# A change to a kernel

A Trainium2 kernel in Tile for eight cores. Each change is traced through the code before it is run; then its result is given, and at the end why.

## The inputs

From the reference program:

~~~python
kernel_name = 'mk_xattn_ffn_d1_seqx_r4_0d354f'
~~~

The reference program's inputs, by name, type and shape, before any split over the cores:

~~~text
x: bfloat16 [4, 512, 256]
ctx_1024: bfloat16 [4, 512, 256]
mask_Bx1x1xS2_ff0: bfloat16 [4, 1, 1, 512]
L0_xattn_W_Q: bfloat16 [16, 256, 64]
L0_xattn_W_K: bfloat16 [16, 256, 64]
L0_xattn_W_V: bfloat16 [16, 256, 64]
L0_xattn_W_O: bfloat16 [16, 64, 256]
L0_xattn_b_Q: bfloat16 [16, 64]
L0_xattn_b_K: bfloat16 [16, 64]
L0_xattn_b_V: bfloat16 [16, 64]
L0_xattn_b_O: bfloat16 [256]
L0_ffn_shared_w1: bfloat16 [512, 256]
L0_ffn_shared_w2: bfloat16 [256, 512]
L0_ffn_expert_w1: bfloat16 [8, 512, 256]
L0_ffn_expert_w2: bfloat16 [8, 256, 512]
L0_ffn_router_w: bfloat16 [8, 256]
L0_ffn_ln_gamma: bfloat16 [256]
L0_ffn_ln_beta: bfloat16 [256]
~~~

## The kernel

This version passes the check below.

~~~python
import concourse.bass as bass
from concourse import mybir
from concourse.libnrt import logical_to_physical_core_id, PhysicalAddress
from concourse.masks import make_identity
from concourse.replica_groups import get_dma_mask_from_physical
F32 = mybir.dt.float32
BF16 = mybir.dt.bfloat16
ACT = mybir.ActivationFunctionType
ALU = mybir.AluOpType
AX = mybir.AxisListType
ALL = ("core_a", "core_b", "hbm")
GROUPS = [list(range(8))]
EPS = 1e-5
SHIFT = 20.0
BIG = 1e30
R_LO, R_HI = 1e-30, 1e18
WARM = (2, 4, 4)
DEPTH = 5
EXPERTS = (1, 2, 3, 4, 5, 6, 7, 0, 8)
def input_shard_spec():
    spec = {
        "x": (("core_a", "core_b"), None, None),
        "ctx_1024": (("core_a", "core_b"), None, None),
        "mask_Bx1x1xS2_ff0": (("core_a", "core_b"), None, None, None),
        "L0_ffn_shared_w1": (ALL, None),
        "L0_ffn_shared_w2": (ALL, None),
        "L0_ffn_expert_w1": (ALL, None, None),
        "L0_ffn_expert_w2": (ALL, None, None),
    }
    for c in "QKVO":
        spec["L0_xattn_W_" + c] = ("hbm", None, None)
    for c in "QKV":
        spec["L0_xattn_b_" + c] = ("hbm", None)
    return spec
def to_rank(arm, dst):
    r = arm.logical % 8
    pa = PhysicalAddress.from_phys(
        logical_to_physical_core_id(arm.logical - r + dst, arm.node_id_4, trn_type="TRN2"), node_id=arm.node_id_4)
    return dict(pid=pa.pnc, routing_id=pa.rid, dma_engine_mask=get_dma_mask_from_physical(arm.pa.phys, pa.phys))
def engines_to(arm, src, dst):
    base = arm.logical - arm.logical % 8
    phys = [logical_to_physical_core_id(base + c, arm.node_id_4, trn_type="TRN2") for c in (src, dst)]
    return bin(get_dma_mask_from_physical(*phys)).count("1")
def kernel(tc, ins, outs):
    nc = tc.nc
    x, ctx, amask = ins["x"], ins["ctx_1024"], ins["mask_Bx1x1xS2_ff0"]
    wq, wk, wv, wo = (ins["L0_xattn_W_" + c] for c in "QKVO")
    bq, bk, bv, bo = (ins["L0_xattn_b_" + c] for c in "QKVO")
    sw1, sw2 = ins["L0_ffn_shared_w1"], ins["L0_ffn_shared_w2"]
    ew1, ew2 = ins["L0_ffn_expert_w1"], ins["L0_ffn_expert_w2"]
    rw, gam, bet = ins["L0_ffn_router_w"], ins["L0_ffn_ln_gamma"], ins["L0_ffn_ln_beta"]
    out = outs[0]
    V, S, T, G = nc.vector, nc.scalar, nc.tensor, nc.gpsimd
    cp_cm = tc.sbuf_pool(name="const", bufs=1)
    wp_cm = tc.sbuf_pool(name="work", bufs=2)
    psw_cm = tc.psum_pool(name="psw", bufs=2)
    pss_cm = tc.psum_pool(name="pss", bufs=4)
    with cp_cm as cp, wp_cm as wp, psw_cm as psw, pss_cm as pss:
        w1all = cp.tile([128, 8, 1024], BF16, name="w1all")
        w2all = cp.tile([128, 8, 1152], BF16, name="w2all")
        wsh1 = cp.tile([128, 2, 512], BF16, name="wsh1")
        recv = cp.tile([128, 2, 256], BF16, name="recv")
        every = [cp.tile([128, 8, 256], BF16, name=f"every{t}") for t in range(2)]
        oks = cp.tile([128, 8, 16], BF16, name="oks")
        recv8 = cp.tile([128, 8, 512], BF16, name="recv8")
        every8 = [cp.tile([128, 8, 256], BF16, name=f"every8{t}") for t in range(2)]
        with tc.collective(
            replica_groups=GROUPS,
            shared_outs=[w1all[:], w2all[:], wsh1[:], recv[:], every[0][:], every[1][:], oks[:], recv8[:], every8[0][:], every8[1][:]],
            sems=10,
        ) as cc:
            s_w, s_w2, s_ws, s_x, s_y0, s_y1, s_f, s_x2, s_y2, s_y3 = cc.sems
            ET = mybir.EngineType
            order = tc.manual_schedule(engines={ET.PE, ET.Activation, ET.DVE, ET.Pool})
            order.__enter__()
            par_v = nc.vector.partition_id() % 2
            q = nc.sync
            ctx_t = cp.tile([128, 4, 256], BF16, name="ctx_t")
            x_t = cp.tile([128, 2, 2, 256], BF16, name="x_t")
            wk_t = cp.tile([128, 2, 512], BF16, name="wk_t")
            wq_t = cp.tile([128, 2, 512], BF16, name="wq_t")
            wv_t = cp.tile([128, 2, 512], BF16, name="wv_t")
            rows = cp.tile([12, 128], BF16, name="rows")
            w1n = cp.tile([128, 4, 256], BF16, name="w1n")
            w2n = cp.tile([128, 3, 512], BF16, name="w2n")
            bv_t = cp.tile([128, 512], BF16, name="bv_t")
            wo_t = cp.tile([128, 4, 256], BF16, name="wo_t")
            bo_t = cp.tile([128, 256], BF16, name="bo_t")
            rows2 = cp.tile([20, 128], BF16, name="rows2")
            def load_w(dst, src, j):
                q.dma_start(
                    dst[:, j, :].rearrange("p (h d) -> p h d", d=64),
                    src.rearrange("h (j p) d -> j p h d", j=2)[j],
                )
            q.dma_start(ctx_t[:], ctx[0].rearrange("(k p) m -> p k m", p=128))
            S.dma_start(x_t[:], x[0].rearrange("(t p two) m -> p t two m", t=2, two=2))
            for i, b in enumerate((bk, bq)):
                q.dma_start(rows[4 * i:4 * i + 4, :], b.rearrange("(c a) d -> c (a d)", a=2))
            q.dma_start(rows[8:12, :], amask[0, 0].rearrange("a (c p) -> (a c) p", p=128))
            q.dma_start(w1n[:], ew1[0].rearrange("(k p) m -> p k m", p=128))
            ones = cp.tile([128, 128], BF16, name="ones")
            V.memset(ones[:], 1.0)
            wrm = cp.tile([128, 512], BF16, name="wrm")
            V.memset(wrm[:], 0.0)
            lt2 = cp.tile([128, 128, 2], BF16, name="lt2")
            V.memset(lt2[:], -BIG)
            V.memset(w2n[:, 2, :], 0.0)
            V.memset(bv_t[:], 0.0)
            for w, src in ((wk_t, wk), (wq_t, wq)):
                for j in range(2):
                    load_w(w, src, j)
            q.dma_start(w2n[:, 0:2, :], ew2[0].rearrange("(k p) m -> p k m", p=128))
            q.dma_start(w2n[0:64, 2, 0:256], sw1[:, :])
            q.dma_start(w2n[64:96, 2, :], sw2[:, :])
            for j in range(2):
                load_w(wv_t, wv, j)
            q.dma_start(bv_t[0:1, :], bv.rearrange("h d -> (h d)").unsqueeze(0))
            q.dma_start(wo_t[:], wo.rearrange("h d m -> (h d) m").rearrange("(c p) m -> p c m", p=128))
            q.dma_start(bo_t[:], bo[:].unsqueeze(0).to_broadcast([128, 256]))
            q.dma_start(rows2[0:2, :], gam.rearrange("(c p) -> c p", p=128))
            q.dma_start(rows2[2:4, :], bet.rearrange("(c p) -> c p", p=128))
            q.dma_start(rows2[4:20, :], rw.rearrange("e (c p) -> (e c) p", p=128))
            S.preload_act_table(ACT.Exp)
            ident = cp.tile([128, 128], BF16, name="ident")
            make_identity(nc, ident[:])
            nshift = cp.tile([128, 1], F32, name="nshift")
            V.memset(nshift[:], -SHIFT)
            id2 = cp.tile([128, 2, 64], BF16, name="id2")
            V.memset(id2[:], 1.0)
            mhalf = cp.tile([128, 4], F32, name="mhalf")
            V.memset(mhalf[:], -0.5)
            iw = cp.tile([128, 3], F32, name="iw")
            V.memset(iw[:], 1.0 / 512)
            V.memset(iw[0:64, 2:3], 1.0 / 256)
            pT0 = [cp.tile([128, 4, 256], BF16, name=f"pT0{i}") for i in range(2)]
            pT1 = [cp.tile([128, 4, 512], BF16, name=f"pT1{i}") for i in range(4)]
            for p in pT0 + pT1:
                V.memset(p[:, :, 0:64], 0.0)
            for h in range(2):
                sl = slice(64 * h, 64 * h + 64)
                G.affine_select(
                    out=lt2[sl], in_=lt2[sl], compare_op=ALU.is_ge, fill=0.0, base=-1,
                    pattern=[[1, 128], [-1, 2]], channel_multiplier=-2,
                )
            for h in range(2):
                sl = slice(64 * h, 64 * h + 64)
                G.affine_select(
                    out=id2[sl], in_=id2[sl], compare_op=ALU.is_equal, fill=0.0, base=0,
                    pattern=[[0, 2], [1, 64]], channel_multiplier=-1,
                )
            par_g = nc.gpsimd.partition_id() % 2
            desc = cp.tile([128, 8], F32, name="desc")
            G.iota(desc[:], pattern=[[-1, 8]], base=8, channel_multiplier=0, allow_small_or_imprecise_dtypes=True)
            cT = cp.tile([128, 2, 512], BF16, name="cT")
            def rstd(dst, ve):
                G.tensor_tensor(dst, ve, mhalf[:, 0:ve.shape[1]], op=ALU.pow)
            st1 = cp.tile([128, 4, 6], F32, name="st1")
            mv1 = cp.tile([128, 4, 2], F32, name="mv1")
            ve1 = cp.tile([128, 4], F32, name="ve1")
            r1 = cp.tile([128, 4], F32, name="r1")
            xn = cp.tile([128, 4, 256], BF16, name="xn")
            xT = cp.tile([128, 2, 512], BF16, name="xT")
            rl_t = cp.tile([128, 36], F32, name="rl")
            rl = rl_t[:, 0:32].rearrange("p (s t h) -> p s t h", s=2, t=2)
            vec = cp.tile([128, 12], F32, name="vec")
            em = cp.tile([128, 4], F32, name="em")
            KT = cp.tile([128, 4, 512], BF16, name="KT")
            QT = cp.tile([128, 4, 512], BF16, name="QT")
            Va = cp.tile([128, 4, 8, 65], BF16, name="Va")
            def proj_mm(w, rhs, c):
                ps = pss.tile([128, 512], F32, tag="s", name="ps_p")
                for j in range(2):
                    T.matmul(ps[:], w[:, j, 128 * c:128 * c + 128], rhs[:, j, :], start=(j == 0), stop=(j == 1))
                return ps
            def proj_ev(eng, dst, ps, c, vcol):
                src = ps[:]
                if eng is V:
                    V.tensor_scalar(dst[:, c, :], src, vec[:, vcol + c:vcol + c + 1], None, op0=ALU.add)
                else:
                    S.activation(dst[:, c, :], src, ACT.Identity, bias=vec[:, vcol + c:vcol + c + 1])
            snd = cp.tile([128, 2304], BF16, name="snd")
            junk = cp.tile([128, 512], BF16, name="junk")
            sc1 = cp.tile([128, 4], F32, name="sc1")
            hs1 = cp.tile([128, 2, 4], F32, name="hs1")
            sc2 = cp.tile([128, 3], F32, name="sc2")
            hs2 = cp.tile([128, 2, 3], F32, name="hs2")
            qa1 = cp.tile([128, 4, 256], BF16, name="qa1")
            qb1 = cp.tile([128, 4, 256], BF16, name="qb1")
            qa2 = cp.tile([128, 3, 512], BF16, name="qa2")
            qb2 = cp.tile([128, 3, 512], BF16, name="qb2")
            def q_abs(src, sc, ii, w):
                for i in ii:
                    S.activation(junk[:, 0:w], src[:, i, :], ACT.Abs, accum_out=sc[:, i:i + 1])
            def q_scale(sc, hs, w):
                if w == 512:
                    V.tensor_tensor(sc[:], sc[:], iw[:], op=ALU.mult)
                    V.tensor_scalar(sc[:], sc[:], 1e-5, None, op0=ALU.max)
                else:
                    V.tensor_scalar(sc[:], sc[:], 1.0 / w, 1e-5, op0=ALU.mult, op1=ALU.max)
                V.tensor_scalar(hs[:, 0], sc[:], 0.5, None, op0=ALU.mult)
                V.tensor_scalar(hs[:, 1], sc[:], -0.5, None, op0=ALU.mult)
            def q_cmp(src, sc, hs, a, b, i, sub=G):
                V.tensor_scalar(a[:, i, :], src[:, i, :], hs[:, 0, i:i + 1], sc[:, i:i + 1], op0=ALU.is_gt, op1=ALU.mult)
                V.tensor_scalar(b[:, i, :], src[:, i, :], hs[:, 1, i:i + 1], sc[:, i:i + 1], op0=ALU.is_lt, op1=ALU.mult)
                sub.tensor_tensor(a[:, i, :], a[:, i, :], b[:, i, :], op=ALU.subtract)
            def w1_t():
                ps = pss.tile([128, 1024], BF16, tag="s", name="ps_w1")
                for d in range(2):
                    for f in range(4):
                        T.transpose(ps[:, d * 512 + f * 128: d * 512 + (f + 1) * 128], qa1[:, f, d * 128:(d + 1) * 128], ident[:])
                V.tensor_copy(snd[:, 0:1024], ps[:])
            def w2_t():
                ps = pss.tile([128, 1024], BF16, tag="s", name="ps_w2")
                for f in range(4):
                    for d in range(2):
                        T.transpose(ps[:, f * 256 + d * 128: f * 256 + (d + 1) * 128], qa2[:, d, f * 128:(f + 1) * 128], ident[:])
                V.tensor_copy(snd[:, 1024:2048], ps[:])
            def ws_t():
                ps = pss.tile([128, 256], BF16, tag="s", name="ps_sh")
                for d in range(2):
                    T.transpose(ps[:, 128 + d * 64:128 + (d + 1) * 64], qa2[0:64, 2, d * 128:(d + 1) * 128], ident[0:64, 0:64])
                for f in range(4):
                    T.transpose(ps[:, f * 32:(f + 1) * 32], qa2[64:96, 2, f * 128:(f + 1) * 128], ident[64:96, 64:96])
                V.tensor_copy(snd[:, 2048:2304], ps[:])
            def send_w1():
                inc = cc.remote_dma_broadcast_einops(w1all[:], snd[:, 0:1024], remote_sem=s_w, repeat="R p f -> S p R f")
                cc.wait_inc(s_w, inc, acquire=[w1all[:]])
            def send_w2():
                inc = cc.remote_dma_broadcast_einops(w2all[:], snd[:, 1024:2176], remote_sem=s_w2, repeat="R p f -> S p R f")
                cc.wait_inc(s_w2, inc, acquire=[w2all[:]])
                inc = cc.remote_dma_broadcast_einops(
                    wsh1[:], snd[:, 2176:2304].rearrange("p (d f) -> p d f", d=2), remote_sem=s_ws, repeat="R p d f -> S p d (R f)")
                cc.wait_inc(s_ws, inc, acquire=[wsh1[:]])
            ltri = cp.tile([128, 2, 128], BF16, name="ltri")
            z = cp.tile([128, 2, 2, 8, 64], BF16, name="z")
            KB = (((1, 64, 64), (0, 128, 128)), ((3, 64, 64), (2, 128, 128), (1, 256, 128), (0, 384, 128)))
            SB = (((1, 0, 64), (0, 64, 128), (0, 128, 192)), ((3, 0, 64), (2, 64, 128), (2, 128, 192), (1, 192, 320), (0, 320, 448)))
            last_exp = [None]
            def scores(s, t, q, pT, prs):
                qe = 256 * s + 128 * (t + 1)
                for pr in prs:
                    c = 2 * q + pr
                    if t == 1 or pr == 0:
                        ps = psw.tile([128, 2, 512], F32, tag="w", name="ps_s")
                    base = 192 * pr if t == 0 else 0
                    for a in range(2):
                        T.matmul(
                            ps[:, a, base:base + 128], ltri[64 * a:64 * a + 64, s, :],
                            id2[64 * a:64 * a + 64].rearrange("p b i -> p (b i)"), start=(base == 0), stop=False)
                    for k, lo, hi in SB[t]:
                        for a in range(2):
                            T.matmul(
                                ps[:, a, base + lo:base + hi],
                                KT[64 * a:64 * a + 64, c, k * 128:(k + 1) * 128],
                                QT[64 * a:64 * a + 64, c, qe - (hi - lo) if hi != 128 else qe - 128:qe if hi != 128 else qe - 64],
                                start=False, stop=(k == 0 and hi != 128 and (t == 1 or pr == 1)))
                    if t == 1:
                        S.activation(pT[:, 2 * pr:2 * pr + 2, 64:512], ps[:, :, 0:448], ACT.Exp, bias=nshift[:, 0:1], scale=0.125)
                if t == 0:
                    S.activation(
                        pT[:, :, 64:256].rearrange("p (r a) q -> p a r q", a=2),
                        ps[:, :, 0:384].rearrange("p a (r q) -> p a r q", r=2),
                        ACT.Exp, bias=nshift[:, 0:1], scale=0.125)
            def values(s, t, q, pT):
                po = pss.tile([128, 4, 65], F32, tag="s", name="ps_o")
                for i in range(4):
                    for bi, (k, o, n) in enumerate(KB[t]):
                        o = o + n - 128
                        T.matmul(po[:, i, :], pT[:, i, o:o + 128], Va[:, k, 4 * q + i, :], start=(bi == 0), stop=(bi == len(KB[t]) - 1))
                r = rl[:, s, t, 4 * q:4 * q + 4]
                V.reciprocal(r, po[:, :, 64])
                V.tensor_tensor(z[:, s, t, 4 * q:4 * q + 4, :], po[:, :, 0:64], r.unsqueeze(2).to_broadcast([128, 4, 64]), op=ALU.mult)
            zT = cp.tile([128, 2, 2, 4, 128], BF16, name="zT")
            xb = cp.tile([128, 2, 256], F32, name="xb")
            spart = cp.tile([128, 2, 256], BF16, name="spart")
            x1 = cp.tile([128, 2, 256], F32, name="x1")
            def z_t(s, t, ev=V.tensor_copy):
                ps = pss.tile([128, 4, 128], BF16, tag="s", name="ps_z")
                for c in range(4):
                    T.transpose(ps[:, c, :], z[:, s, t, 2 * c:2 * c + 2, :], ident[:])
                ev(zT[:, s, t], ps[:])
            def wo_mm(s, t, ev=V.tensor_copy):
                po = pss.tile([128, 256], F32, tag="s", name="ps_wo")
                for c in range(4):
                    T.matmul(po[:], zT[:, s, t, c, :], wo_t[:, c, :], start=(c == 0), stop=(c == 3))
                if s == 0:
                    ev(spart[:, t, :], po[:])
                else:
                    V.tensor_tensor(x1[:, t, :], po[:], xb[:, t, :], op=ALU.add)
            vec2 = cp.tile([128, 4], F32, name="vec2")
            rwT = cp.tile([128, 16], BF16, name="rwT")
            hT = cp.tile([128, 2, 2, 128], BF16, name="hT")
            gate = cp.tile([128, 2, 8], F32, name="gate")
            def ln2(t):
                st = wp.tile([128, 6], F32, name="st")
                mv = wp.tile([128, 2], F32, name="mv")
                ve = wp.tile([128, 1], F32, name="ve")
                r2 = wp.tile([128, 1], F32, name="r2")
                V.bn_stats(st[:], x1[:, t, :])
                V.bn_aggr(mv[:], st[:])
                V.tensor_scalar(ve[:], mv[:, 1:2], 1.0 + EPS, EPS * EPS, op0=ALU.mult, op1=ALU.add)
                rstd(r2[:], ve[:])
                return mv, r2
            def ln2_b(t, mv, r2):
                hn = wp.tile([128, 256], BF16, name="hn")
                V.tensor_scalar(hn[:], x1[:, t, :], mv[:, 0:1], r2[:, 0:1], op0=ALU.subtract, op1=ALU.mult)
                return hn
            def ffn_in(t, hn):
                ps = pss.tile([128, 2, 128], BF16, tag="s", name="ps_h")
                for d in range(2):
                    T.transpose(ps[:, d, :], hn[:, d * 128:(d + 1) * 128], ident[:])
                for d in range(2):
                    V.tensor_scalar(hT[:, t, d, :], ps[:, d, :], vec2[:, d:d + 1], vec2[:, 2 + d:3 + d], op0=ALU.mult, op1=ALU.add)
            def route(t):
                pl = pss.tile([128, 8], F32, tag="s", name="ps_l")
                for d in range(2):
                    T.matmul(pl[:], hT[:, t, d, :], rwT[:, bass.ds(d, 8, 2)], start=(d == 0), stop=(d == 1))
                mx = wp.tile([128, 1], F32, name="mx")
                dl = wp.tile([128, 8], F32, name="dl")
                th = wp.tile([128, 8], F32, name="th")
                sm = wp.tile([128, 1], F32, name="sm")
                oh = wp.tile([128, 8], F32, name="oh")
                mo = wp.tile([128, 1], F32, name="mo")
                V.tensor_reduce(mx[:], pl[:], axis=AX.X, op=ALU.max)
                V.tensor_scalar(dl[:], pl[:], mx[:, 0:1], None, op0=ALU.subtract)
                S.activation(th[:], dl[:], ACT.Tanh, scale=0.5)
                V.scalar_tensor_tensor(oh[:], dl[:], 0.0, desc[:], op0=ALU.is_ge, op1=ALU.mult)
                V.tensor_reduce(mo[:], oh[:], axis=AX.X, op=ALU.max)
                V.tensor_scalar(oh[:], oh[:], mo[:, 0:1], None, op0=ALU.is_equal)
                V.tensor_scalar(th[:], th[:], -0.5, 0.5, op0=ALU.mult, op1=ALU.add)
                V.reciprocal(th[:], th[:])
                V.tensor_reduce(sm[:], th[:], axis=AX.X, op=ALU.add)
                V.tensor_scalar(sm[:], sm[:], -8.0, None, op0=ALU.add)
                V.reciprocal(sm[:], sm[:])
                V.tensor_scalar(gate[:, t, :], oh[:], sm[:, 0:1], None, op0=ALU.mult)
            yb = cp.tile([128, 2, 256], BF16, name="yb")
            def check():
                ok = cp.tile([128, 36], F32, name="ok")
                okc = cp.tile([128, 1], F32, name="okc")
                okb = cp.tile([128, 16], BF16, name="okb")
                V.tensor_scalar(ok[:], rl_t[:], R_LO, None, op0=ALU.is_ge)
                V.scalar_tensor_tensor(ok[:], rl_t[:], R_HI, ok[:], op0=ALU.is_le, op1=ALU.mult)
                V.tensor_reduce(okc[:], ok[:], axis=AX.X, op=ALU.min)
                V.tensor_copy(okb[:], okc[:].to_broadcast([128, 16]))
                inc = cc.remote_dma_broadcast_einops(oks[:], okb[:], remote_sem=s_f, repeat="R p f -> S p R f")
                cc.wait_inc(s_f, inc, acquire=[oks[:]])
            def verdict():
                ps = pss.tile([1, 128], F32, tag="s", name="ps_ok")
                T.matmul(ps[:], ones[:, 0:1], oks[:].rearrange("p r f -> p (r f)"), start=True, stop=True)
                V.tensor_reduce(okf[:], ps[:], axis=AX.X, op=ALU.add)
                V.tensor_copy(oki[:], okf[:])
            okf = cp.tile([1, 1], F32, name="okf")
            oki = cp.tile([1, 1], mybir.dt.int32, name="oki")
            def up(t, e):
                ph = psw.tile([128, 4, 128], F32, tag="w", name="ps_h1")
                for f in range(4):
                    for d in range(2):
                        if e == 0:
                            w = wsh1[:, d, f * 128:(f + 1) * 128]
                        else:
                            w = w1all[:, e - 1, d * 512 + f * 128: d * 512 + (f + 1) * 128]
                        T.matmul(ph[:, f, :], w, hT[:, t, d, :], start=(d == 0), stop=(d == 1))
                h1 = wp.tile([128, 4, 128], BF16, name="h1", bufs=DEPTH + 2)
                S.activation(h1[:], ph[:], ACT.Silu)
                return h1
            def down(t, e, h1):
                po = pss.tile([128, 256], F32, tag="s", name="ps_eo")
                for f in range(4):
                    w = w2all[:, :, 1024 + f * 32:1056 + f * 32] if e == 0 else w2all[:, e - 1, f * 256:(f + 1) * 256]
                    T.matmul(po[:], h1[:, f, :], w, start=(f == 0), stop=(f == 3))
                if e == 0:
                    V.tensor_tensor(x1[:, t, :], po[:], x1[:, t, :], op=ALU.add)
                else:
                    dst = yb if e == 8 else x1
                    V.scalar_tensor_tensor(dst[:, t, :], po[:], gate[:, t, e - 1:e], x1[:, t, :], op0=ALU.mult, op1=ALU.add)
            def late_vecs():
                rps = pss.tile([128, 20], BF16, tag="s", name="rps2")
                T.transpose(rps[:], rows2[0:20, :], ident[0:20, 0:20])
                V.tensor_copy(vec2[:], rps[:, 0:4])
                V.tensor_copy(rwT[:], rps[:, 4:20])
            def xb_base():
                for t in range(2):
                    G.tensor_tensor(xb[:, t, :], x_t[:, t, bass.ds(par_g, 1), :].rearrange("p o m -> p (o m)"), bo_t[:], op=ALU.add)
            def v_mm(k):
                ps = pss.tile([128, 512], F32, tag="s", name="ps_v")
                for j in range(2):
                    T.matmul(ps[:], cT[:, j, k * 128:(k + 1) * 128], wv_t[:, j, :], start=(j == 0), stop=False)
                T.matmul(ps[:], ones[:], bv_t[:], start=False, stop=True)
                return ps
            def v_ev(k, ps):
                src = ps[:].rearrange("p (h d) -> p h d", d=64)
                if k % 2 == 0:
                    S.activation(Va[:, k, :, 0:64], src, ACT.Copy, scale=em[:, k:k + 1])
                else:
                    V.tensor_scalar(Va[:, k, :, 0:64], src, em[:, k:k + 1], None, op0=ALU.mult)
            def warm(n):
                for _ in range(n):
                    ps = pss.tile([128, 512], F32, tag="s", name="ps_warm")
                    T.matmul(ps[:], ones[:], wrm[:], start=True, stop=True)
            warm(WARM[0])
            for j in range(2):
                ps = pss.tile([128, 512], BF16, tag="s", name="ps_c")
                for k in range(4):
                    T.transpose(ps[:, k * 128:(k + 1) * 128], ctx_t[:, k, j * 128:(j + 1) * 128], ident[:])
                (V.tensor_copy if j == 0 else S.copy)(cT[:, j, :], ps[:])
            rps = pss.tile([128, 12], BF16, tag="s", name="rps")
            T.transpose(rps[:], rows[0:12, :], ident[0:12, 0:12])
            V.tensor_copy(vec[:], rps[:])
            sides = (1 - par_v, par_v)
            def ln_stats(s):
                for t in range(2):
                    V.bn_stats(st1[:, 2 * s + t, :], x_t[:, t, bass.ds(sides[s], 1), :].rearrange("p o m -> p (o m)"))
            def ln_aggr(s):
                for t in range(2):
                    V.bn_aggr(mv1[:, 2 * s + t, :], st1[:, 2 * s + t, :])
                sl = slice(2 * s, 2 * s + 2)
                V.tensor_scalar(ve1[:, sl], mv1[:, sl, 1], EPS, None, op0=ALU.add)
                rstd(r1[:, sl], ve1[:, sl])
            def ln_xn(s):
                for t in range(2):
                    i = 2 * s + t
                    V.tensor_scalar(xn[:, i, :], x_t[:, t, bass.ds(sides[s], 1), :].rearrange("p o m -> p (o m)"),
                                    mv1[:, i, 0:1], r1[:, i:i + 1], op0=ALU.subtract, op1=ALU.mult)
            def ln_xT(s):
                for j in range(2):
                    ps = pss.tile([128, 256], BF16, tag="s", name="ps_x")
                    for t in range(2):
                        T.transpose(ps[:, t * 128:(t + 1) * 128], xn[:, 2 * s + t, j * 128:(j + 1) * 128], ident[:])
                    (V.tensor_copy if j == 0 or s == 1 else S.copy)(xT[:, j, 256 * s:256 * s + 256], ps[:])
            def q_mm(s, c2):
                pq = []
                for c in (2 * c2, 2 * c2 + 1):
                    ps = pss.tile([128, 256], F32, tag="s", name="ps_q")
                    for j in range(2):
                        T.matmul(ps[:], wq_t[:, j, 128 * c:128 * c + 128], xT[:, j, 256 * s:256 * s + 256], start=(j == 0), stop=(j == 1))
                    pq.append(ps)
                return pq
            def q_ev(s, c2, pq):
                for c, ps in zip((2 * c2, 2 * c2 + 1), pq):
                    dst, b = QT[:, c, 256 * s:256 * s + 256], vec[:, 4 + c:5 + c]
                    if c % 2 == 0:
                        V.tensor_scalar(dst, ps[:], b, None, op0=ALU.add)
                    else:
                        S.activation(dst, ps[:], ACT.Identity, bias=b)
            units = [(0, 0, 0), (0, 1, 0), (0, 0, 1), (0, 1, 1), (1, 1, 0), (1, 1, 1), (1, 0, 0), (1, 0, 1)]
            pts = [(pT0, pT1)[t][sum(t == v for _, v, _ in units[:u]) % (2 + 2 * t)] for u, (_, t, _) in enumerate(units)]
            def sc(u, *prs):
                scores(*units[u], pts[u], prs or (0, 1))
            def pv(u):
                values(*units[u], pts[u])
            ln_stats(0)
            ln_aggr(0)
            for s, side in enumerate((1 - par_g, par_g)):
                G.tensor_copy(ltri[:, s, :].unsqueeze(2), lt2[:, :, bass.ds(side, 1)])
            ln_stats(1)
            q_abs(w1n, sc1, range(4), 256)
            S.activation(em[:], vec[:, 8:12], ACT.Exp)
            warm(WARM[1])
            k0 = [proj_mm(wk_t, cT, c) for c in (0, 1)]
            ln_xn(0)
            ln_aggr(1)
            G.tensor_scalar(rl_t[:, 32:36], em[:], 1.0, None, op0=ALU.add)
            for k in range(4):
                G.tensor_copy(Va[:, k, :, 64:65].rearrange("p h o -> p (h o)"), em[:, k:k + 1].to_broadcast([128, 8]))
            ln_xT(0)
            proj_ev(V, KT, k0[0], 0, 0)
            proj_ev(S, KT, k0[1], 1, 0)
            q00 = q_mm(0, 0)
            q_ev(0, 0, q00)
            q_abs(w2n, sc2, [0], 512)
            q_scale(sc1, hs1, 256)
            q_cmp(w1n, sc1, hs1, qa1, qb1, 0)
            sc(0)
            sc(1, 0)
            k1 = [proj_mm(wk_t, cT, c) for c in (2, 3)]
            q_cmp(w1n, sc1, hs1, qa1, qb1, 1)
            q01 = q_mm(0, 1)
            proj_ev(V, KT, k1[0], 2, 0)
            proj_ev(S, KT, k1[1], 3, 0)
            q_ev(0, 1, q01)
            ln_xn(1)
            q_cmp(w1n, sc1, hs1, qa1, qb1, 2, V)
            sc(1, 1)
            v0 = v_mm(0)
            ln_xT(1)
            v_ev(0, v0)
            sc(2)
            sc(3, 0)
            q_cmp(w1n, sc1, hs1, qa1, qb1, 3, V)
            q10 = q_mm(1, 0)
            V.tensor_reduce(sc2[:, 2:3], w2n[:, 2, :], axis=AX.X, op=ALU.add, apply_absolute_value=True)
            q_ev(1, 0, q10)
            w1_t()
            send_w1()
            sc(3, 1)
            v1 = v_mm(1)
            v_ev(1, v1)
            q11 = q_mm(1, 1)
            q_ev(1, 1, q11)
            sc(4, 0)
            V.tensor_reduce(sc2[:, 1:2], w2n[:, 1, :], axis=AX.X, op=ALU.add, apply_absolute_value=True)
            v2 = v_mm(2)
            v_ev(2, v2)
            sc(4, 1)
            q_scale(sc2, hs2, 512)
            q_cmp(w2n, sc2, hs2, qa2, qb2, 0)
            v3 = v_mm(3)
            v_ev(3, v3)
            pv(0)
            sc(5, 0)
            pv(2)
            q_cmp(w2n, sc2, hs2, qa2, qb2, 1)
            pv(1)
            sc(5, 1)
            pv(3)
            z_t(0, 0, S.copy)
            sc(6)
            wo_mm(0, 0, S.copy)
            z_t(0, 1)
            q_cmp(w2n, sc2, hs2, qa2, qb2, 2)
            sc(7)
            xb_base()
            wo_mm(0, 1)
            count = set()
            for arm in tc.SwitchCoreId([ET.Pool]):
                r = arm.logical % 8
                cc.remote_dma(recv[:], spart[:], remote_sem=s_x, **to_rank(arm, r ^ 1))
                count.add(engines_to(arm, r ^ 1, r))
            (count,) = count
            cc.wait_inc(s_x, count, acquire=[recv[:]])
            S.preload_act_table(ACT.Silu)
            pv(4)
            pv(5)
            ws_t()
            w2_t()
            send_w2()
            z_t(1, 1, S.copy)
            late_vecs()
            for t in (1, 0):
                G.tensor_tensor(xb[:, t, :], xb[:, t, :], recv[:, t, :], op=ALU.add)
            pv(6)
            wo_mm(1, 1)
            ln = ln2(1)
            pv(7)
            hn = ln2_b(1, *ln)
            warm(WARM[2])
            ffn_in(1, hn)
            z_t(1, 0)
            steps = [(t, e) for t in (1, 0) for e in EXPERTS]
            h1s = {steps[0]: up(*steps[0])}
            wo_mm(1, 0)
            h1s[steps[1]] = up(*steps[1])
            ln = ln2(0)
            h1s[steps[2]] = up(*steps[2])
            hn = ln2_b(0, *ln)
            h1s[steps[3]] = up(*steps[3])
            route(1)
            for i in range(4, DEPTH):
                h1s[steps[i]] = up(*steps[i])
            for i, (t, e) in enumerate(steps):
                if i == 2:
                    ffn_in(0, hn)
                if i == 4:
                    route(0)
                if i == 6:
                    check()
                if i == 12:
                    verdict()
                if i + DEPTH < len(steps):
                    h1s[steps[i + DEPTH]] = up(*steps[i + DEPTH])
                down(t, e, h1s.pop((t, e)))
                if e == 8:
                    sem = (s_y0, s_y1)[t]
                    for arm in tc.SwitchCoreId([ET.Pool, ET.SP]):
                        r = arm.logical % 8
                        cc.remote_dma(every[t][:, r, :], yb[:, t, :], remote_sem=sem, **to_rank(arm, 0))
                        if r == 0:
                            cc.wait_inc(sem, sum(engines_to(arm, c, 0) for c in range(8)), acquire=[every[t][:]])
                            nc.sync.dma_start(
                                out.rearrange("b (t p two) m -> t p b two m", t=2, two=2)[t],
                                every[t][:].rearrange("p (b two) m -> p b two m", two=2),
                            )
            order.__exit__(None, None, None)
            good = nc.values_load(oki[0:1, 0:1], min_val=0, max_val=8 * 128 * 16)
            with tc.If(good < 8 * 128 * 16):
                par_v = nc.vector.partition_id() % 2
                pid_v = nc.vector.partition_id()
                peer_v = nc.s_assert_within(pid_v + 1 - 2 * (pid_v % 2), 0, 7)
                mrow = cp.tile([128, 512], BF16, name="mrow")
                nc.sync.dma_start(mrow[:], amask[0, 0].to_broadcast([128, 512]))
                two = cp.tile([128, 2], F32, name="two")
                G.iota(two[:], pattern=[[1, 2]], base=0, channel_multiplier=0, allow_small_or_imprecise_dtypes=True)
                pars = cp.tile([128, 2], F32, name="pars")
                for s in range(2):
                    V.tensor_copy(pars[:, s:s + 1], two[:, bass.ds(1 - par_v if s == 0 else par_v, 1)])
                Vb = cp.tile([128, 4, 512], BF16, name="Vb")
                for k in range(4):
                    ps = pss.tile([128, 512], F32, tag="s", name="ps_v")
                    for j in range(2):
                        T.matmul(ps[:], cT[:, j, k * 128:(k + 1) * 128], wv_t[:, j, :], start=(j == 0), stop=False)
                    T.matmul(ps[:], ones[:], bv_t[:], start=False, stop=True)
                    V.tensor_copy(Vb[:, k, :], ps[:])
                for s in range(2):
                    for t in range(2):
                        dist = wp.tile([128, 512], F32, name="dist")
                        G.iota(dist[:], pattern=[[-1, 512]], base=256 * t, channel_multiplier=2, allow_small_or_imprecise_dtypes=True)
                        causal = wp.tile([128, 512], F32, name="causal")
                        V.tensor_scalar(causal[:], dist[:], pars[:, s:s + 1], 0.0, op0=ALU.add, op1=ALU.is_ge)
                        off = wp.tile([128, 512], F32, name="off")
                        V.tensor_scalar(off[:], causal[:], -1.0, 1e5, op0=ALU.add, op1=ALU.mult)
                        V.tensor_tensor(off[:], off[:], mrow[:], op=ALU.add)
                        for h in range(8):
                            rows_ = slice(64 * (h % 2), 64 * (h % 2) + 64)
                            q0 = 256 * s + 128 * t
                            ps = pss.tile([128, 512], F32, tag="s", name="ps_f")
                            T.matmul(ps[:], QT[rows_, h // 2, q0:q0 + 128], KT[rows_, h // 2, :], start=True, stop=True)
                            sc = wp.tile([128, 512], F32, name="sc")
                            V.scalar_tensor_tensor(sc[:], ps[:], 0.125, causal[:], op0=ALU.mult, op1=ALU.mult)
                            V.tensor_tensor(sc[:], sc[:], off[:], op=ALU.add)
                            mx = wp.tile([128, 1], F32, name="fmx")
                            V.tensor_reduce(mx[:], sc[:], axis=AX.X, op=ALU.max)
                            V.tensor_scalar(mx[:], mx[:], -1.0, None, op0=ALU.mult)
                            pb = wp.tile([128, 512], BF16, name="pb")
                            den = wp.tile([128, 1], F32, name="den")
                            S.activation(pb[:], sc[:], ACT.Exp, bias=mx[:, 0:1], accum_out=den[:])
                            V.reciprocal(den[:], den[:])
                            ps = pss.tile([128, 4, 128], BF16, tag="s", name="ps_p")
                            for k in range(4):
                                T.transpose(ps[:, k, :], pb[:, k * 128:(k + 1) * 128], ident[:])
                            pt = wp.tile([128, 4, 128], BF16, name="pt")
                            S.copy(pt[:], ps[:])
                            po = pss.tile([128, 64], F32, tag="s", name="ps_fo")
                            for k in range(4):
                                T.matmul(po[:], pt[:, k, :], Vb[:, k, 64 * h:64 * h + 64], start=(k == 0), stop=(k == 3))
                            V.tensor_scalar(z[:, s, t, h, :], po[:], den[:, 0:1], None, op0=ALU.mult)
                for t in range(2):
                    V.tensor_tensor(xb[:, t, :], x_t[:, t, bass.ds(par_v, 1), :].rearrange("p o m -> p (o m)"), bo_t[:], op=ALU.add)
                for s in range(2):
                    for t in range(2):
                        z_t(s, t)
                        wo_mm(s, t)
                inc = cc.remote_dma_broadcast_einops(recv8[:], spart[:].rearrange("p t m -> p (t m)"), remote_sem=s_x2, repeat="R p f -> S p R f")
                cc.wait_inc(s_x2, inc, acquire=[recv8[:]])
                for t in range(2):
                    V.tensor_tensor(x1[:, t, :], x1[:, t, :], recv8[:, bass.ds(peer_v, 1), t * 256:(t + 1) * 256].rearrange("p o m -> p (o m)"), op=ALU.add)
                    ffn_in(t, ln2_b(t, *ln2(t)))
                    route(t)
                    for e in range(9):
                        down(t, e, up(t, e))
                    sem = (s_y2, s_y3)[t]
                    inc = cc.remote_dma_broadcast_einops(every8[t][:], yb[:, t, :], remote_sem=sem, repeat="R p f -> S p R f")
                    cc.wait_inc(sem, inc, acquire=[every8[t][:]])
                    nc.sync.dma_start(
                        out.rearrange("b (t p two) m -> t p b two m", t=2, two=2)[t],
                        every8[t][:].rearrange("p (b two) m -> p b two m", two=2),
                    )
~~~

## The check

Each version is built for the chip and then run in the instruction-level simulator with its race detector on. The run must end, and the outputs must be finite and agree with the reference within bounds. A version can fail by a data race, a semaphore race, a deadlock, NaN or inf, wrong values, a read of memory that it has not written, or a refusal by the build. The simulator fills memory that was never written with NaN and refuses most reads of bytes that still belong to an earlier tile. Tile gives a tile its slot at its first write; tiles of one tag take their slots in the order in which the code first writes them, while other ready work may be reordered; a deadlock over slots is found when the kernel is built.

## Change 1, to the kernel above

~~~diff
--- before.py
+++ after.py
@@ -14,7 +14,7 @@
 SHIFT = 20.0
 BIG = 1e30
 R_LO, R_HI = 1e-30, 1e18
-WARM = (2, 4, 4)
+WARM = (2, 4, 9)
 DEPTH = 5
 EXPERTS = (1, 2, 3, 4, 5, 6, 7, 0, 8)
 def input_shard_spec():
@@ -77,9 +77,9 @@
             q = nc.sync
             ctx_t = cp.tile([128, 4, 256], BF16, name="ctx_t")
             x_t = cp.tile([128, 2, 2, 256], BF16, name="x_t")
-            wk_t = cp.tile([128, 2, 512], BF16, name="wk_t")
-            wq_t = cp.tile([128, 2, 512], BF16, name="wq_t")
-            wv_t = cp.tile([128, 2, 512], BF16, name="wv_t")
+            wk_t = cp.tile([128, 8, 2, 64], BF16, name="wk_t")
+            wq_t = cp.tile([128, 8, 2, 64], BF16, name="wq_t")
+            wv_t = cp.tile([128, 8, 2, 64], BF16, name="wv_t")
             rows = cp.tile([12, 128], BF16, name="rows")
             w1n = cp.tile([128, 4, 256], BF16, name="w1n")
             w2n = cp.tile([128, 3, 512], BF16, name="w2n")
@@ -87,13 +87,14 @@
             wo_t = cp.tile([128, 4, 256], BF16, name="wo_t")
             bo_t = cp.tile([128, 256], BF16, name="bo_t")
             rows2 = cp.tile([20, 128], BF16, name="rows2")
-            def load_w(dst, src, j):
-                q.dma_start(
-                    dst[:, j, :].rearrange("p (h d) -> p h d", d=64),
-                    src.rearrange("h (j p) d -> j p h d", j=2)[j],
-                )
-            q.dma_start(ctx_t[:], ctx[0].rearrange("(k p) m -> p k m", p=128))
-            S.dma_start(x_t[:], x[0].rearrange("(t p two) m -> p t two m", t=2, two=2))
+            def load_w(dst, src):
+                q.dma_start(dst[:], src.rearrange("h (p j) d -> p h j d", j=2))
+            q.dma_start(x_t[:], x[0].rearrange("(t p two) m -> p t two m", t=2, two=2))
+            S.dma_start(ctx_t[:], ctx[0].rearrange("(k p) m -> p k m", p=128))
+            lt2 = cp.tile([128, 128, 2], BF16, name="lt2")
+            V.memset(lt2[:], -BIG)
+            load_w(wk_t, wk)
+            load_w(wq_t, wq)
             for i, b in enumerate((bk, bq)):
                 q.dma_start(rows[4 * i:4 * i + 4, :], b.rearrange("(c a) d -> c (a d)", a=2))
             q.dma_start(rows[8:12, :], amask[0, 0].rearrange("a (c p) -> (a c) p", p=128))
@@ -102,18 +103,12 @@
             V.memset(ones[:], 1.0)
             wrm = cp.tile([128, 512], BF16, name="wrm")
             V.memset(wrm[:], 0.0)
-            lt2 = cp.tile([128, 128, 2], BF16, name="lt2")
-            V.memset(lt2[:], -BIG)
             V.memset(w2n[:, 2, :], 0.0)
             V.memset(bv_t[:], 0.0)
-            for w, src in ((wk_t, wk), (wq_t, wq)):
-                for j in range(2):
-                    load_w(w, src, j)
             q.dma_start(w2n[:, 0:2, :], ew2[0].rearrange("(k p) m -> p k m", p=128))
             q.dma_start(w2n[0:64, 2, 0:256], sw1[:, :])
             q.dma_start(w2n[64:96, 2, :], sw2[:, :])
-            for j in range(2):
-                load_w(wv_t, wv, j)
+            load_w(wv_t, wv)
             q.dma_start(bv_t[0:1, :], bv.rearrange("h d -> (h d)").unsqueeze(0))
             q.dma_start(wo_t[:], wo.rearrange("h d m -> (h d) m").rearrange("(c p) m -> p c m", p=128))
             q.dma_start(bo_t[:], bo[:].unsqueeze(0).to_broadcast([128, 256]))
@@ -142,15 +137,7 @@
                     out=lt2[sl], in_=lt2[sl], compare_op=ALU.is_ge, fill=0.0, base=-1,
                     pattern=[[1, 128], [-1, 2]], channel_multiplier=-2,
                 )
-            for h in range(2):
-                sl = slice(64 * h, 64 * h + 64)
-                G.affine_select(
-                    out=id2[sl], in_=id2[sl], compare_op=ALU.is_equal, fill=0.0, base=0,
-                    pattern=[[0, 2], [1, 64]], channel_multiplier=-1,
-                )
             par_g = nc.gpsimd.partition_id() % 2
-            desc = cp.tile([128, 8], F32, name="desc")
-            G.iota(desc[:], pattern=[[-1, 8]], base=8, channel_multiplier=0, allow_small_or_imprecise_dtypes=True)
             cT = cp.tile([128, 2, 512], BF16, name="cT")
             def rstd(dst, ve):
                 G.tensor_tensor(dst, ve, mhalf[:, 0:ve.shape[1]], op=ALU.pow)
@@ -170,7 +157,7 @@
             def proj_mm(w, rhs, c):
                 ps = pss.tile([128, 512], F32, tag="s", name="ps_p")
                 for j in range(2):
-                    T.matmul(ps[:], w[:, j, 128 * c:128 * c + 128], rhs[:, j, :], start=(j == 0), stop=(j == 1))
+                    T.matmul(ps[:], w[:, 2 * c:2 * c + 2, j, :], rhs[:, j, :], start=(j == 0), stop=(j == 1))
                 return ps
             def proj_ev(eng, dst, ps, c, vcol):
                 src = ps[:]
@@ -384,7 +371,7 @@
             def v_mm(k):
                 ps = pss.tile([128, 512], F32, tag="s", name="ps_v")
                 for j in range(2):
-                    T.matmul(ps[:], cT[:, j, k * 128:(k + 1) * 128], wv_t[:, j, :], start=(j == 0), stop=False)
+                    T.matmul(ps[:], cT[:, j, k * 128:(k + 1) * 128], wv_t[:, :, j, :], start=(j == 0), stop=False)
                 T.matmul(ps[:], ones[:], bv_t[:], start=False, stop=True)
                 return ps
             def v_ev(k, ps):
@@ -397,15 +384,6 @@
                 for _ in range(n):
                     ps = pss.tile([128, 512], F32, tag="s", name="ps_warm")
                     T.matmul(ps[:], ones[:], wrm[:], start=True, stop=True)
-            warm(WARM[0])
-            for j in range(2):
-                ps = pss.tile([128, 512], BF16, tag="s", name="ps_c")
-                for k in range(4):
-                    T.transpose(ps[:, k * 128:(k + 1) * 128], ctx_t[:, k, j * 128:(j + 1) * 128], ident[:])
-                (V.tensor_copy if j == 0 else S.copy)(cT[:, j, :], ps[:])
-            rps = pss.tile([128, 12], BF16, tag="s", name="rps")
-            T.transpose(rps[:], rows[0:12, :], ident[0:12, 0:12])
-            V.tensor_copy(vec[:], rps[:])
             sides = (1 - par_v, par_v)
             def ln_stats(s):
                 for t in range(2):
@@ -425,14 +403,14 @@
                 for j in range(2):
                     ps = pss.tile([128, 256], BF16, tag="s", name="ps_x")
                     for t in range(2):
-                        T.transpose(ps[:, t * 128:(t + 1) * 128], xn[:, 2 * s + t, j * 128:(j + 1) * 128], ident[:])
+                        T.transpose(ps[:, t * 128:(t + 1) * 128], xn[:, 2 * s + t, bass.ds(j, 128, 2)], ident[:])
                     (V.tensor_copy if j == 0 or s == 1 else S.copy)(xT[:, j, 256 * s:256 * s + 256], ps[:])
             def q_mm(s, c2):
                 pq = []
                 for c in (2 * c2, 2 * c2 + 1):
                     ps = pss.tile([128, 256], F32, tag="s", name="ps_q")
                     for j in range(2):
-                        T.matmul(ps[:], wq_t[:, j, 128 * c:128 * c + 128], xT[:, j, 256 * s:256 * s + 256], start=(j == 0), stop=(j == 1))
+                        T.matmul(ps[:], wq_t[:, 2 * c:2 * c + 2, j, :], xT[:, j, 256 * s:256 * s + 256], start=(j == 0), stop=(j == 1))
                     pq.append(ps)
                 return pq
             def q_ev(s, c2, pq):
@@ -450,27 +428,45 @@
                 values(*units[u], pts[u])
             ln_stats(0)
             ln_aggr(0)
+            for h in range(2):
+                sl = slice(64 * h, 64 * h + 64)
+                G.affine_select(
+                    out=id2[sl], in_=id2[sl], compare_op=ALU.is_equal, fill=0.0, base=0,
+                    pattern=[[0, 2], [1, 64]], channel_multiplier=-1,
+                )
+            desc = cp.tile([128, 8], F32, name="desc")
+            G.iota(desc[:], pattern=[[-1, 8]], base=8, channel_multiplier=0, allow_small_or_imprecise_dtypes=True)
             for s, side in enumerate((1 - par_g, par_g)):
                 G.tensor_copy(ltri[:, s, :].unsqueeze(2), lt2[:, :, bass.ds(side, 1)])
+            warm(WARM[0])
+            for j in range(2):
+                ps = pss.tile([128, 512], BF16, tag="s", name="ps_c")
+                for k in range(4):
+                    T.transpose(ps[:, k * 128:(k + 1) * 128], ctx_t[:, k, bass.ds(j, 128, 2)], ident[:])
+                (V.tensor_copy if j == 0 else S.copy)(cT[:, j, :], ps[:])
+            rps = pss.tile([128, 12], BF16, tag="s", name="rps")
+            T.transpose(rps[:], rows[0:12, :], ident[0:12, 0:12])
+            V.tensor_copy(vec[:], rps[:])
+            ln_xn(0)
             ln_stats(1)
-            q_abs(w1n, sc1, range(4), 256)
             S.activation(em[:], vec[:, 8:12], ACT.Exp)
-            warm(WARM[1])
             k0 = [proj_mm(wk_t, cT, c) for c in (0, 1)]
-            ln_xn(0)
+            ln_xT(0)
+            for c in (0, 1):
+                proj_ev(S, KT, k0[c], c, 0)
             ln_aggr(1)
             G.tensor_scalar(rl_t[:, 32:36], em[:], 1.0, None, op0=ALU.add)
             for k in range(4):
                 G.tensor_copy(Va[:, k, :, 64:65].rearrange("p h o -> p (h o)"), em[:, k:k + 1].to_broadcast([128, 8]))
-            ln_xT(0)
-            proj_ev(V, KT, k0[0], 0, 0)
-            proj_ev(S, KT, k0[1], 1, 0)
+            warm(WARM[1])
             q00 = q_mm(0, 0)
+            V.tensor_reduce(sc1[:, 0:2], w1n[:, 0:2, :], axis=AX.X, op=ALU.add, apply_absolute_value=True)
+            q_abs(w1n, sc1, [2, 3], 256)
             q_ev(0, 0, q00)
-            q_abs(w2n, sc2, [0], 512)
             q_scale(sc1, hs1, 256)
             q_cmp(w1n, sc1, hs1, qa1, qb1, 0)
             sc(0)
+            q_abs(w2n, sc2, [0], 512)
             sc(1, 0)
             k1 = [proj_mm(wk_t, cT, c) for c in (2, 3)]
             q_cmp(w1n, sc1, hs1, qa1, qb1, 1)
@@ -515,12 +511,12 @@
             pv(3)
             z_t(0, 0, S.copy)
             sc(6)
-            wo_mm(0, 0, S.copy)
             z_t(0, 1)
             q_cmp(w2n, sc2, hs2, qa2, qb2, 2)
+            wo_mm(0, 0, S.copy)
+            wo_mm(0, 1)
             sc(7)
             xb_base()
-            wo_mm(0, 1)
             count = set()
             for arm in tc.SwitchCoreId([ET.Pool]):
                 r = arm.logical % 8
@@ -531,13 +527,13 @@
             S.preload_act_table(ACT.Silu)
             pv(4)
             pv(5)
+            z_t(1, 1, S.copy)
             ws_t()
             w2_t()
+            G.tensor_tensor(xb[:, 1, :], xb[:, 1, :], recv[:, 1, :], op=ALU.add)
             send_w2()
-            z_t(1, 1, S.copy)
             late_vecs()
-            for t in (1, 0):
-                G.tensor_tensor(xb[:, t, :], xb[:, t, :], recv[:, t, :], op=ALU.add)
+            G.tensor_tensor(xb[:, 0, :], xb[:, 0, :], recv[:, 0, :], op=ALU.add)
             pv(6)
             wo_mm(1, 1)
             ln = ln2(1)
@@ -597,7 +593,7 @@
                 for k in range(4):
                     ps = pss.tile([128, 512], F32, tag="s", name="ps_v")
                     for j in range(2):
-                        T.matmul(ps[:], cT[:, j, k * 128:(k + 1) * 128], wv_t[:, j, :], start=(j == 0), stop=False)
+                        T.matmul(ps[:], cT[:, j, k * 128:(k + 1) * 128], wv_t[:, :, j, :], start=(j == 0), stop=False)
                     T.matmul(ps[:], ones[:], bv_t[:], start=False, stop=True)
                     V.tensor_copy(Vb[:, k, :], ps[:])
                 for s in range(2):
~~~

### Trace

**Step 1. Hunks in order.**
- `WARM` third entry 4 to 9: nine `ps_warm` tiles on tag "s" (4 slots) instead of four.
- `wk_t`, `wq_t`, `wv_t` become `[128, 8, 2, 64]`, 2048 bytes per partition as before.
- `load_w` makes one DMA per weight. `x_t` moves to SP, `ctx_t` to the ACT queue. The `lt2` memset and the K and Q loads move up.
- The `id2` selects and the `desc` iota move behind `ln_aggr(0)`.
- `proj_mm`, `q_mm`, `v_mm` and the fallback `Vb` loop take the new weight indices. Transposes of `ctx_t` and `xn` read `bass.ds(j, 128, 2)`.
- The first warm, `ps_c` and `rps` blocks move behind `ltri`. `ln_xn(0)` and `ln_xT(0)` move up, and both K evictions go to ACT.
- `sc1[:, 0:2]` now comes from a VectorE reduce; `q_abs(w2n, sc2, [0], 512)` goes after `sc(0)`.
- `wo_mm(0, 0)` and `wo_mm(0, 1)` sit together before `sc(7)`. `z_t(1, 1)` precedes `ws_t`. The `xb` adds are split around `send_w2`.

**Step 2. Does the contraction still pair the same rows?** `"h (p j) d -> p h j d"` with j=2 puts row 2p+j of W at partition p: p=0 has rows 0 and 1, p=64 has 128 and 129, p=127 has 254 and 255. The transposed side reads columns `bass.ds(j, 128, 2)`; `rwT[:, bass.ds(d, 8, 2)]` in the passing version shows the order start, count, step. For j=0 the columns are 0, 2, …, 254, and for j=1 they are 1, 3, …, 255, inside 256. Partition p of `cT[:, j]` and `xT[:, j]` therefore holds feature 2p+j, and the sums over j and p cover all 256 once.

**Step 3. Is any consumer left on the old layout?** `cT` is read by `proj_mm`, `v_mm` and the fallback loop; all three weight operands changed. `xT` is read only by `q_mm`, changed too, and `ln_xT` serves both s. `hT` comes from `hn` with the old contiguous halves and meets `vec2`, `rwT`, `w1all` and `wsh1`, none of which changed. No mixed pair remains.

**Step 4. Output columns and bias.** `w[:, 2 * c:2 * c + 2, j, :]` gives heads 2c and 2c+1, 64 each: 128 columns in the order (a, d). The bias rows are `"(c a) d -> c (a d)"`, the same order. For c=3 the heads are 6 and 7. `wv_t[:, :, j, :]` is [128, 8, 64], 512 columns in (h, d) order, matching `bv_t` and the `"p (h d) -> p h d"` view at eviction.

**Step 5. Operand legality.** The stationary slice has free steps 128 and 1 elements with counts 2 and 64; partitions come from dim 0 alone. `T.transpose(ps[:, c, :], z[:, s, t, 2 * c:2 * c + 2, :], ...)` already hands a [128, 2, 64] operand to the side that the Trainium skill's TensorE page describes as `in.T @ identity`, though that one is contiguous. The operand format holds step and count pairs, so the gap is expressible. A moving [128, 8, 64] against a flat [128, 512] output resembles `w2all[:, :, 1024 + f * 32:...]`, [128, 8, 32] into [128, 256], also gapped. The stepped transposes step only their input; the outputs stay dense bf16 runs of 128, so the pairwise two-byte PSUM writes stay aligned. The DMA joins j and d into 128-element runs, equal in size on both sides.

**Step 6. First PSUM slots, by hand.** Tag "s": warm 0 and 1 take slots 0, 1; `ps_c` 2, 3; `rps` 0; `k0` 1, 2; `ps_x` 3, 0. `k0[1]` needs the VectorE copy of `ps_c` j=0; `ps_x` j=0 needs the ACT copy of j=1; `ps_x` j=1 needs the `vec` copy. All stand earlier on those engines. `warm(4)` then needs at most slots 1, 2, 3, 0: both K evictions and both `xT` copies. ACT order is copy `cT`, Exp for `em`, copy `xT` j=1, then K 0 and K 1; none waits on the warm matmuls. Could `q00` close a cycle? It needs `xT` and free slots, already supplied. No cycle appears.

**Step 7. VectorE and Pool order at the start.** VectorE runs `ln_stats(0)`, `ln_aggr(0)`, `cT` j=0, `vec`, `ln_xn(0)`, `ln_stats(1)`, `xT` j=0, `ln_aggr(1)`. `ln_xn(0)` needs `r1[:, 0:2]` from Pool's pow, which precedes the `id2` selects and needs `ve1` and `mhalf`, both written earlier. `ln_aggr(1)` follows `ln_stats(1)`, so `st1[:, 2:4]` is written. Pool writes `id2`, `desc` and `ltri` before `sc(0)` or `route` is traced. `lt2` has its memset before its select, and the select before the `ltri` copies. No name is read ahead of its writer.

**Step 8. Quantisation scales.** `V.tensor_reduce(sc1[:, 0:2], w1n[:, 0:2, :], axis=AX.X, ...)` takes [128, 2, 256] to [128, 2] in F32. ACT fills columns 2 and 3 through `q_abs(w1n, sc1, [2, 3], 256)`. All four exist before `q_scale(sc1, hs1, 256)`. For `sc2`, column 0 is written after `sc(0)`, columns 2 and 1 by later reduces, and `q_scale(sc2, hs2, 512)` follows them all. Only the summing order changes, so nearly the same threshold results.

**Step 9. The output projection block.** `z_t(0, 0)` on ACT, then `sc(6)`, `z_t(0, 1)` on VectorE, then the two `wo_mm`. Each reads its own `zT[:, 0, t]`, already written. `sc(6)` reuses the first `pT0`, read by `pv(0)`; `sc(7)` the second, read by `pv(2)`; both readers stand earlier on PE. `spart` is complete before `cc.remote_dma(recv[:], spart[:], ...)`. `S.preload_act_table(ACT.Silu)` still follows the last Exp of the main path.

**Step 10. Can Pool block all cores?** The add on `xb[:, 1, :]` now waits for `recv` ahead of `send_w2`. The peer's `remote_dma` for `s_x` precedes its own add in Pool order and needs only `spart`, never `w2all`. Both cores of a pair send before either waits, so the wait is met. Both adds still follow `cc.wait_inc(s_x, count, acquire=[recv[:]])` and `xb_base()`, and `wo_mm(1, 1)` and `wo_mm(1, 0)` come after the add each reads. The `s_w2` and `s_ws` waits keep their counts.

**Step 11. `z_t(1, 1)` and the nine warms.** Units 4 and 5 are (1,1,0) and (1,1,1), so `pv(4)` and `pv(5)` fill `z[:, 1, 1]` first. The nine warms share four slots; each successor writes after a matmul on the same PE queue, and the first four wait at most on evictions traced earlier on VectorE. `ffn_in` then finds a slot, likely one freed by the warm matmuls themselves.

**Step 12. Weighing.** No certain fault was met. The riskiest new access is the gapped stationary `w[:, 2 * c:2 * c + 2, j, :]` against the regrouped `cT`. Its values are closed by `"h (p j) d -> p h j d"` paired with `bass.ds(j, 128, 2)`; its shape is legal as step and count pairs. The second risk is the Pool wait before `send_w2`, closed by the earlier send. The forecast is a pass, with a builder check on the stationary shape as the remaining doubt.

Verdict before the run: it passes the check (chance of passing: 85 in 100).

### Result

The version was refused by the build.

~~~text
AssertionError: matmul: the stationary operand (lhsT) lowers to [[1024, 128], [128, 2], [1, 64]], which must be a [K, M] pattern with exactly one free dimension (got 3 dims including the partition dim); slice or rearrange lhsT so its free dims merge (the compiler back end: "RHS AP can only have one free dimension")
~~~

## Trying a fix

The message refuses a stationary operand that lowers to [[1024, 128], [128, 2], [1, 64]]: 1024 elements is one partition's row over 128 partitions, and the free part has two heads of 64 columns, 128 elements apart. That is `w[:, 2 * c:2 * c + 2, j, :]` on `[128, 8, 2, 64]`: the other j sits between the heads, so the free dims cannot merge. The change's layout lines for `wk_t` and `wq_t` set it off; `proj_mm` meets it first, and `q_mm` has the same slip. `wv_t` is the moving operand, gapped as `w2all` already is. Step 5 took step and count pairs as enough. A repair must give K and Q 128 adjacent columns for each j. Regrouping on Pool does so behind `ltri` while each weight keeps its single DMA and its 2p+j row order.

~~~diff
--- before.py
+++ after.py
@@ -78,6 +78,8 @@
             ctx_t = cp.tile([128, 4, 256], BF16, name="ctx_t")
             x_t = cp.tile([128, 2, 2, 256], BF16, name="x_t")
-            wk_t = cp.tile([128, 8, 2, 64], BF16, name="wk_t")
-            wq_t = cp.tile([128, 8, 2, 64], BF16, name="wq_t")
+            wk_r = cp.tile([128, 8, 2, 64], BF16, name="wk_r")
+            wq_r = cp.tile([128, 8, 2, 64], BF16, name="wq_r")
+            wk_t = cp.tile([128, 2, 512], BF16, name="wk_t")
+            wq_t = cp.tile([128, 2, 512], BF16, name="wq_t")
             wv_t = cp.tile([128, 8, 2, 64], BF16, name="wv_t")
             rows = cp.tile([12, 128], BF16, name="rows")
@@ -94,6 +96,6 @@
             lt2 = cp.tile([128, 128, 2], BF16, name="lt2")
             V.memset(lt2[:], -BIG)
-            load_w(wk_t, wk)
-            load_w(wq_t, wq)
+            load_w(wk_r, wk)
+            load_w(wq_r, wq)
             for i, b in enumerate((bk, bq)):
                 q.dma_start(rows[4 * i:4 * i + 4, :], b.rearrange("(c a) d -> c (a d)", a=2))
@@ -158,5 +160,5 @@
                 ps = pss.tile([128, 512], F32, tag="s", name="ps_p")
                 for j in range(2):
-                    T.matmul(ps[:], w[:, 2 * c:2 * c + 2, j, :], rhs[:, j, :], start=(j == 0), stop=(j == 1))
+                    T.matmul(ps[:], w[:, j, 128 * c:128 * c + 128], rhs[:, j, :], start=(j == 0), stop=(j == 1))
                 return ps
             def proj_ev(eng, dst, ps, c, vcol):
@@ -411,5 +413,5 @@
                     ps = pss.tile([128, 256], F32, tag="s", name="ps_q")
                     for j in range(2):
-                        T.matmul(ps[:], wq_t[:, 2 * c:2 * c + 2, j, :], xT[:, j, 256 * s:256 * s + 256], start=(j == 0), stop=(j == 1))
+                        T.matmul(ps[:], wq_t[:, j, 128 * c:128 * c + 128], xT[:, j, 256 * s:256 * s + 256], start=(j == 0), stop=(j == 1))
                     pq.append(ps)
                 return pq
@@ -439,4 +441,7 @@
             for s, side in enumerate((1 - par_g, par_g)):
                 G.tensor_copy(ltri[:, s, :].unsqueeze(2), lt2[:, :, bass.ds(side, 1)])
+            for dst, raw in ((wk_t, wk_r), (wq_t, wq_r)):
+                for j in range(2):
+                    G.tensor_copy(dst[:, j, :].rearrange("p (h d) -> p h d", d=64), raw[:, :, j, :])
             warm(WARM[0])
             for j in range(2):
~~~

Every K and Q stationary slice is again 128 adjacent elements, in head order, with feature 2p+j at partition p, so values and bias order hold. The four Pool copies wait only for the two weight loads and precede both projections on no circular path. They add 4096 bytes per partition, and a rough sum stays below the usable space. The remaining risk is a second refusal or race that the build error hid, such as in the stepped transposes. Chance of passing: 85 in 100.

The patched version passed the check.

The pass confirms that contiguous K and Q slices meet the rule and that the gapped moving slices of `wv_t` and the stepped transposes are accepted; the patched version was not run on a chip. The patch cures the fault. It gives up 4096 bytes per partition and puts four Pool copies ahead of `ln_aggr(1)`'s pow and both projections. "wait only for the two weight loads" is false: they also queue behind earlier Pool work, such as `ltri`. "A repair must give K and Q 128 adjacent columns for each j" is stricter than the message, which asks only for one free dimension: 128 columns at one constant step would also be one free dimension. No other place needs mending.

## Why change 1 failed

The rule comes from the message: a matmul's stationary operand must lower to a [K, M] pattern with one free dimension. Two free pairs of more than one element, the inner one at step 1, merge only when the outer step equals the inner run, here 64. Before the change, `w[:, j, 128 * c:128 * c + 128]` and its `wq_t` twin cut one contiguous run out of a `[128, 2, 512]` tile, which protected both projections. The build refuses the version, so no program exists.

The trace in hindsight. Step 5 went wrong. It saw the gapped slice and closed with "so the gap is expressible", taking the general step-and-count layout as leave for the stationary operand. The precedent it set beside that slice does not fit: `z[:, s, t, 2 * c:2 * c + 2, :]` is contiguous and merges to 128. The other, `w2all[:, :, 1024 + f * 32:...]`, was cited for the moving operand `wv_t[:, :, j, :]` and says nothing about the stationary one.

The printed code held a warning. Every stationary slice in the version before the change, such as `KT[64 * a:64 * a + 64, c, k * 128:(k + 1) * 128]` or the old `w[:, j, 128 * c:128 * c + 128]`, reduces to one free dimension. The Trainium skill's SBUF page describes what the chip's operand layout can hold; the build's narrower test decides here.

Step 12 repeated the error as "its shape is legal as step and count pairs", though it named this slice as the riskiest access. Steps 2 to 4 hold, and the pass of the patched version, which keeps the 2p+j row order, agrees with them.

To carry over. When a weight tile's layout is reordered, compute the free step and count pairs of each slice used as the matmul's stationary operand, and check that they merge into one. A gapped pattern accepted on the moving side is no precedent.
